# Macaron transformer block: routed expert passes around linear attention and feed-forward

A Trainium2 kernel in raw Bass, and a series of changes to it. Each change is traced through the code, then its result is given.

The kernel takes 2048 tokens in four groups through a routed expert pass, linear attention with a feed-forward part, and a second routed expert pass. Each expert pass runs over `NT` = 23 tiles of 128 rows: rows are fetched by DMA, `turn` transposes them into `bank[0]` or `bank[1]`, `take_x` copies them to `xT`, `up` fills a hidden bank, the scalar engine makes `hT`, `down` accumulates in `bank[4]` or `bank[5]`, and `take_y` evacuates that bank. The routing before each pass ranks tokens per expert with matmuls that accumulate in one PSUM bank, and the vector engine turns the ranks into slot positions and tile lists. The gpsimd engine issues the indirect gathers and scatters, and the sync engine loads expert weights and stores finished tiles. All five instruction streams are written by hand, so only counted semaphores such as `xg_T`, `xT_ready`, `h_ps`, `hT_ready`, `y_ps` and `y_ready` order one engine after another.

## The inputs

The reference program's inputs, by name, type and shape:

~~~text
L0_attn_x: float32 [4, 512, 128]
L0_attn_ln1_g: float32 [128]
L0_attn_ln1_b: float32 [128]
L0_attn_wq: float32 [128, 128]
L0_attn_wk: float32 [128, 128]
L0_attn_wv: float32 [128, 128]
L0_attn_wo: float32 [128, 128]
L0_attn_ln2_g: float32 [128]
L0_attn_ln2_b: float32 [128]
L0_attn_w1: float32 [128, 512]
L0_attn_w2: float32 [512, 128]
L0_ffn_router_W: float32 [128, 8]
L0_ffn_router_b: float32 [8]
L0_ffn_W1: float32 [8, 128, 512]
L0_ffn_b1: float32 [8, 512]
L0_ffn_W2: float32 [8, 512, 128]
L0_ffn_b2: float32 [8, 128]
~~~

## The kernel

This version passes the check below. Parts that the changes do not touch are left out, as marked.

~~~python
import numpy as np
import concourse.bass as bass
from concourse import mybir
from contextlib import ExitStack
P = 128
D = 128
B = 4
S = 512
TOK = B * S
T = TOK // P
GT = S // P
NG = T // GT
NE = 8
F = 512
FC = F // P
H = 16
DH = D // H
LEVELS = 256
HALF = LEVELS // 2
NT = (TOK + NE * (P - 1)) // P
NV = NG * NE
TPE = TOK // P
TPE_BITS = TPE.bit_length() - 1
UPTO = [(S * (g + 1) + NE * (P - 1)) // P for g in range(NG)]
BACK = {17: (0, 1), 18: (2, 3), 20: (4, 5), 21: (6, 7)}
PICKED = 2 * GT
PARTS = 2
NV1 = PARTS * NE
SURE = (TOK - S - NE * (P - 1) + P - 1) // P
CODES = NE * TPE + 1
ALIGNED = 32
MEAN_AT, RSTD_AT, TOK_AT, LG_AT = D, D + 1, D + 2, D + 4
PW = LG_AT + NE
FILL = CODES * P * PW // P
UNROLL = 8
RING = 4
FIRST = 3
LEAD = 4
AHEAD = UNROLL + 2
UNPACED, STEP, PACED_BACK = 5, 1.53, 2
FILL_AT, FILL_PARTS = 10, 4
ROWS_BY_ACT = 4
ROWS_BY_POOL = 3
POOL_ROWS = 2
W2_BY_ACT = 3
H1_BY_POOL = 2
WARM_START, WARM_FRONT, WARM_ROUTE, WARM_GATHER, WARM_STEP, WARM_TAIL = 14, 6, 16, 14, 6, 10
EPS = 1e-5
MAGIC = 1.5 * 2.0 ** 23
W1_AT, B1_AT, B2_AT, W2_AT, EW = 0, F, F + FC, F + FC + D, F + FC + D + FC * D
CW = W2_AT
def bc(ap, shape):
    return ap.broadcast_to(list(shape))
def macaron_kernel(nc, x_d, g1_d, b1_d, wq_d, wk_d, wv_d, wo_d, g2_d, b2_d, w1_d, w2_d,
# ... lines 55 to 57 left out
    ALU, ACT, AX = mybir.AluOpType, mybir.ActivationFunctionType, mybir.AxisListType.X
    x_v = x_d.rearrange("b (p j) d -> p b j d", j=GT)
    xn_scr = nc.dram_tensor("xn_scratch", [TOK, D], f32, kind="Internal").ap()
    xn_scr_v = xn_scr.rearrange("(b p j) d -> p b j d", b=NG, j=GT)
    slot_scr = nc.dram_tensor("slot_scratch", [NT * P, D], f32, kind="Internal").ap()
    slot_scr_v = slot_scr.rearrange("(k p) d -> p k d", p=P)
    row_scr = nc.dram_tensor("row_scratch", [CODES * P, PW], f32, kind="Internal").ap()
# ... lines 65 to 68 left out
    with ctx:
        def sb(name, shape, dt=f32):
            return ctx.enter_context(nc.sbuf_tensor(name, shape, dt))
        def sem(name):
            return ctx.enter_context(nc.semaphore(name))
# ... lines 74 to 176 left out
        bank = [ctx.enter_context(nc.psum_tensor(f"bank{i}", [P, 512], f32)) for i in range(8)]
# ... lines 178 to 287 left out
        PICKS = [[(0, 2), (2, 2)], [(g, 1) for g in range(NG)]]
        def picks(m, g=NG - 1):
            return m * len(PICKS[0]) + 1 + [first + n > g for first, n in PICKS[m]].index(True)
        LN = [(kind, b) for kind in ("m0", "l", "m1") for b in range(B)]
        LN_AT = {k: i + 1 for i, k in enumerate(LN)}
        def uses(ahead):
            return len(range(ahead, NT, UNROLL))
        class Tile:
            def __init__(self, k):
                self.k, self.parity, self.slot = k, k % 2, k % RING
                self.ahead, self.round = k % UNROLL, k // UNROLL
        def load_list(eng, table, most):
            return nc.values_load_multi_w_load_instructions(
                table, [eng.engine], min_val=0, max_val=most,
                skip_runtime_bounds_check_because="the engine that makes the table clamps all of it to this range")[1]
        def within(value, most):
            return nc.s_assert_within(value, min_val=0, max_val=most, skip_runtime_bounds_check_because=
                                      "codes are clamped to 0 to 128, and 128 is taken as 127")
        def expert_of(code):
            return within(within(code - (code >> (TPE_BITS + 3)), NE * TPE - 1) >> TPE_BITS, NE - 1)
        def load_rows(eng, t, code):
            eng.dma_start(Xp[:, t.ahead, :], row_scr_v[bass.ds(code, 1), :, :].squeeze(0)).then_inc(xp_in[t.ahead], 16)
        def group_of(k):
            return [k < n for n in UPTO].index(True)
        def tiles_of(g):
            return UPTO[g] - (UPTO[g - 1] if g else 0)
        def load_w2(eng, experts):
            for e in experts:
                eng.dma_start(ew[:, e, W2_AT:EW].rearrange("p (c d) -> p c d", d=D),
                              ew2_d[e, :, :].rearrange("(c p) d -> p c d", p=P)).then_inc(w2_in, 16)
        def up_bank(k, c):
            return bank[6] if k + 1 == NT and c >= FC // 2 else bank[2 + k % 2]
        def xn_bank(m, g):
            return 0 if m else g % 2
        def hidden_bank(c):
            return bank[(2, 3, 4, 1)[c]]
        def row_bank(b, j):
            return bank[(7, 6, 1, 3)[j]] if b + 1 == B else bank[6 + b % 2]
        def logits_bank(m, g):
            return 5 if m or g < 2 else 6
        block = ctx.enter_context(nc.Block(no_gpsimd_drain=True))
        @block.sync
        def _(sp):
            for g in range(NG):
                sp.dma_start(x[:, g * GT:(g + 1) * GT, :], x_v[:, g, :, :]).then_inc(x_in[g], 16)
            sp.dma_start(rb[:, :], rb_d.unsqueeze(0).broadcast_to([P, NE])).then_inc(rb_in, 16)
            sp.dma_start(eb1r[:, :], eb1_d.rearrange("e (c p) -> (e c) p", p=P)).then_inc(eb_in, 16)
            sp.dma_start(ew[:, :, B2_AT:W2_AT], eb2_d.unsqueeze(0).broadcast_to([P, NE, D])).then_inc(ew_in, 16)
            sp.dma_start(ew[:, :, W1_AT:W1_AT + F], ew1_d.rearrange("e p f -> p e f")).then_inc(ew_in, 16)
            load_w2(sp, range(NE - W2_BY_ACT))
# ... lines 338 to 341 left out
            def load_weights(t, e):
                sp.dma_start(ewc[t.ahead], ew[:, bass.ds(e, 1), 0:CW].squeeze(1)).then_inc(ewc_in[t.ahead], 16)
            def store_slots(k):
                sp.dma_start(slot_scr_v[:, k, :], ysb[:, k, :]).then_inc(y_stored[group_of(k)], 16)
            sp.wait_ge(whole_ready, 1)
            codes = load_list(sp, codei[0:1, 0:NT], NE * TPE - 1)
            sp.wait_ge(ew_in, 16 * 2)
            sp.wait_ge(ebias_ready, 1)
            for k in range(NT):
                t = Tile(k)
                if k == 1:
                    sp.wait_ge(g_in[0], 16)
                if k >= FIRST:
                    sp.wait_ge(xg_T, max(1, k - LEAD))
                if k >= UNROLL:
                    sp.wait_ge(y_ready, 1 + k - UNROLL)
                    store_slots(k - UNROLL)
                load_weights(t, expert_of(codes[k]))
            for n, k in enumerate(range(NT - UNROLL, NT)):
                sp.wait_ge(y_ready, 1 + k)
                store_slots(k)
                for out, src in attention_weights[2 * n:2 * n + 2]:
                    sp.dma_start(out, src).then_inc(w_in, 16)
            sp.wait_ge(fill_ready, FILL_PARTS)
            sp.wait_ge(yb_in[NG - 1], 16 * GT)
            for at in range(0, FILL, T * D):
                n = min(T * D, FILL - at)
                sp.dma_start(row_fill_v[:, at:at + n], xn[:, :, :].rearrange("p t d -> p (t d)")[:, 0:n]).then_inc(fill_done, 16)
            sp.wait_ge(list_ready, 1)
            first = load_list(sp, lists[0:1, 1, 0:FIRST], NE - 1)
            sp.wait_ge(b2_halved, 1)
            for k in range(FIRST):
                load_weights(Tile(k), first[k])
            sp.wait_ge(codes_ready, 1)
            codes = load_list(sp, lists[0:1, 0, 0:NT], CODES - 1)
            for k in range(FIRST, NT):
# ... lines 378 to 383 left out
                if k >= UNROLL:
                    sp.wait_ge(out_done[t.ahead], 16 * t.round)
                    load_rows(sp, t, codes[k])
                    sp.wait_ge(o_ready, 1 + k - UNROLL)
                sp.wait_ge(xg_T, NT + max(1, k - LEAD))
                load_weights(t, expert_of(codes[k]))
            for u in range(UNROLL):
                sp.wait_ge(out_done[u], 16 * uses(u))
        @block.gpsimd
        def _(pool):
            chain = [0]
            def link(ins):
                chain[0] += 1
                ins.then_inc(pool_chain, 1)
                pool.wait_ge(pool_chain, chain[0])
            g = nc.gpsimd
            g.memset(ident[:, :], 0.0).then_inc(pool_chain, 1)
            g.memset(ones_bf[:, :], 1.0).then_inc(pool_chain, 1)
            g.memset(bmask[:, :, :], 1.0).then_inc(pool_chain, 1)
            g.memset(hmask[:, :], 1.0).then_inc(pool_chain, 1)
            g.memset(before[:, :], 1.0).then_inc(pool_chain, 1)
            g.memset(avg[:, :], 1.0 / D).then_inc(pool_chain, 1)
            g.memset(sel_end[:, :, :], 1.0).then_inc(pool_chain, 1)
# ... lines 407 to 415 left out
            g.memset(mhalf[:, :, :], -0.5).then_inc(const_ready, 1)
            pool.wait_ge(pool_chain, chain[0])
            g.affine_select(out=ident[:, :], in_=ident[:, :], compare_op=ALU.not_equal, fill=1.0, base=0,
                            pattern=[[-1, P]], channel_multiplier=1).then_inc(const_ready, 1)
# ... lines 420 to 423 left out
            def where(t, op, base, pattern, p, fill):
                return g.affine_select(out=t, in_=t, compare_op=op, fill=fill, base=base, pattern=pattern,
                                       channel_multiplier=p)
# ... lines 427 to 436 left out
            def step_selectors():
                link(where(sel_step[:, :, :], ALU.not_equal, -NE * (NG - 1), [[NE, NG], [-1, NE]], 1, -1.0))
                link(where(sel_step[:, :, 0:NE - 1], ALU.not_equal, -NE * NG - 1, [[NE, NG], [-1, NE - 1]], 1, 1.0))
                where(sel_step[:, :, NE - 1:NE], ALU.not_equal, -NE * (NG - 1), [[NE, NG], [0, 1]], 1, 1.0
                      ).then_inc(const_ready, 1)
# ... lines 442 to 447 left out
            def normaliser(at):
# ... lines 449 to 454 left out
                if kind == "m1":
                    pool.wait_ge(pool_chain, chain[0])
                    g.tensor_tensor(out=v, in0=vin[:, a, :, 0:1], in1=mhalf[:, :, 0:1], op=ALU.pow).then_inc(rstd_ready, 1)
                    return
                if kind == "l":
                    g.tensor_scalar(nmean[:, a, :, :], mv[:, ts, 0:1], -1.0, None, ALU.mult).then_inc(pool_chain, 1)
                    chain[0] += 1
                    pool.wait_ge(pool_chain, chain[0])
                    link(g.tensor_tensor(out=rstd[:, ts, 0:1], in0=vin[:, a, :, 0:1], in1=mhalf[:, :, 0:1], op=ALU.pow))
                    g.tensor_tensor(out=shift[:, ts, 0:1], in0=rstd[:, ts, 0:1], in1=nmean[:, a, :, :],
                                    op=ALU.mult).then_inc(rstd_ready, 1)
                    return
                pool.wait_ge(pool_chain, chain[0])
                g.tensor_tensor(out=rstd[:, ts, 0:1], in0=vin[:, a, :, 0:1], in1=mhalf[:, :, 0:1], op=ALU.pow
                                ).then_inc(rstd_ready, 1)
            end_selectors()
            pool.wait_ge(const_ready, 2)
            for n in range(NG):
                first_rstd(n)
# ... lines 474 to 489 left out
            last.then_inc(xn_by_pool, 1)
            pool.wait_ge(rf_ready, 1)
            for t in range(T - ROWS_BY_ACT - ROWS_BY_POOL, T - ROWS_BY_ACT):
                g.tensor_scalar(inr[:, t, :], rowid[:, :], rf[:, t:t + 1], token1[:, t:t + 1], ALU.is_equal, ALU.mult
                                ).then_inc(inr_by_pool, 1)
            for m_, pat in ((bmask[:, :, :], [[-DH, H], [0, DH]]), (hmask[:, :], [[-DH, H]])):
                link(g.affine_select(out=m_, in_=m_, compare_op=ALU.is_ge, fill=0.0, base=0,
                                     pattern=pat, channel_multiplier=1))
                g.affine_select(out=m_, in_=m_, compare_op=ALU.is_ge, fill=0.0, base=DH - 1,
                                pattern=[[-s_, n_] for s_, n_ in pat], channel_multiplier=-1).then_inc(const_ready, 1)
            g.memset(pay[:, :, TOK_AT + 1:LG_AT], 0.0).then_inc(pay_ready, 1)
            g.iota(pay[:, :, TOK_AT:TOK_AT + 1].bitcast(i32).squeeze(2).rearrange("p (b j) -> p b j", j=GT),
                   [[S, NG], [1, GT]], base=0, channel_multiplier=GT).then_inc(pay_ready, 1)
            g.memset(vx[:, :, :, D:D + 1], 1.0).then_inc(ones_ready, 1)
            def paced(n):
                half = max(0, int(STEP * n)) - 1
                pool.wait_ge(xg_T, GT + half // 2)
                if half % 2:
                    pool.wait_ge(h_ps, GT - 1 + half // 2)
            def move_rows():
                def gather(k):
                    g.indirect_dma_start(out=Xg[:, k % UNROLL, :], out_offset=None, in_=xn_scr,
                                         in_offset=bass.IndirectOffsetOnAxis(ap=srcu[:, k:k + 1], axis=0)
                                         ).then_inc(g_in[k % UNROLL], 16)
                for b in range(NG):
                    pool.wait_ge(xn_stored[b], 16)
                pool.wait_ge(src_ready, 1)
                for k in range(NT):
                    if k >= UNPACED:
                        paced(k - UNPACED)
                    gather(k)
                    if FILL_AT <= k < FILL_AT + FILL_PARTS:
                        ts = slice((k - FILL_AT) * GT, (k - FILL_AT + 1) * GT)
                        g.memset(xn[:, ts, :], 1.0).then_inc(fill_ready, 1)
                pool.wait_ge(posu_ready, 1)
            def bring_back(group, j):
                t = group * GT + j
                if j == 0:
                    pool.wait_ge(y_stored[group], 16 * tiles_of(group))
                if group < PACED_BACK:
                    paced(NT - UNPACED + t)
                elif group + 1 < NG:
                    pool.wait_ge(y_ready, min(NT - 1, UPTO[group] + 1 + j))
                g.indirect_dma_start(out=Yg[:, t, :], out_offset=None, in_=slot_scr[0:UPTO[group] * P, :],
                                     in_offset=bass.IndirectOffsetOnAxis(ap=posu[:, t:t + 1], axis=0)
                                     ).then_inc(yb_in[group], 16)
            def first_rows(b):
                pool.wait_ge(a_ready, b + 1)
                pool.wait_ge(h1T_ps, b - 1)
                for t in range(b * GT, b * GT + H1_BY_POOL):
                    last = g.tensor_scalar(h1[:, b % 2, t % GT, :], x[:, t, :], rstd[:, t, 1:2], shift[:, t, 1:2],
                                           ALU.mult, ALU.add)
                last.then_inc(h1_by_pool, 1)
            def second_rows(b):
                pool.wait_ge(rstd_ready, LN_AT["l", b])
                if b == 0:
                    pool.wait_ge(h1T_ps, 3)
                else:
                    pool.wait_ge(h2T_ps, b - 1)
                for t in range(b * GT, (b + 1) * GT):
                    last = g.tensor_scalar(h1[:, b % 2, t % GT, :], xi[:, t, :], rstd[:, t, 0:1], shift[:, t, 0:1],
                                           ALU.mult, ALU.add)
                last.then_inc(h2_by_pool, 1)
            def residuals(b):
                if b % 2 == 0:
                    pool.wait_ge(h2_by_pool, 1 + b // 2)
                else:
                    pool.wait_ge(h2_ready, 1 + b // 2)
                g.tensor_tensor(out=xi[:, b * GT:(b + 1) * GT, :], in0=xi[:, b * GT:(b + 1) * GT, :],
                                in1=x[:, b * GT:(b + 1) * GT, :], op=ALU.add).then_inc(res_ready, 1)
            def scatter_rows(b, part=range(GT)):
                pool.wait_ge(pos_ready, b + 1)
                for j in part:
                    t = b * GT + j
                    g.indirect_dma_start(out=row_scr, out_offset=bass.IndirectOffsetOnAxis(ap=posu1[:, t:t + 1], axis=0),
                                         in_=pay[:, t, :], in_offset=None).then_inc(scattered[b], 16)
            def store_rows():
                for k in range(NT):
                    t = Tile(k)
                    pool.wait_ge(o_ready, k + 1)
                    g.indirect_dma_start(
                        out=out_rows, in_=ysb[:, k, :], in_offset=None, bounds_check=TOK - 1, oob_is_err=False,
                        out_offset=bass.IndirectOffsetOnAxis(ap=Xp[:, t.ahead, TOK_AT:TOK_AT + 1].bitcast(u32), axis=0)
                        ).then_inc(out_done[t.ahead], 16)
            move_rows()
            for b in range(B):
                for j in range(GT):
                    bring_back(b, j)
            pool.wait_ge(w_in, 16 * 10)
            g.tensor_scalar(gb[:, 2:4], gb[:, 2:4], 10.0, None, ALU.mult).then_inc(gb_ready, 1)
            first_rows(2)
            g.tensor_scalar(ew[:, :, B1_AT:W2_AT], ew[:, :, B1_AT:W2_AT], 0.5, None, ALU.mult).then_inc(b2_halved, 1)
            first_rows(3)
            normaliser(LN_AT["l", 0] - 1)
            second_rows(0)
# ... lines 585 to 592 left out
            residuals(B - 1)
            pool.wait_ge(fill_done, 16 * len(range(0, FILL, T * D)))
            for b in range(1, B):
                ahead_of = GT // 2 if b + 1 < B else 1
# ... lines 597 to 602 left out
        def _(act):
            A = nc.scalar.activation
            def take_xn(m, g):
                act.wait_ge(xnT_ps, m * NG + g + 1)
                A(xnT[:, g * GT:(g + 1) * GT, :], bank[xn_bank(m, g)][:, :], ACT.Copy).then_inc(xnT_ready, 1)
            def take_last_xn():
                for n, bk in enumerate((0, 4)):
                    act.wait_ge(xnT_ps, 2 * NG + n)
                    A(xnT[:, T - GT + 2 * n:T - GT + 2 * n + 2, :], bank[bk][:, 2 * n * P:(2 * n + 2) * P], ACT.Copy
                      ).then_inc(xnT_ready, 1)
            def exponentials():
                act.wait_ge(lg_ready, picks(0))
                A(ex[:, :, :], lg[:, :, :], ACT.Exp).then_inc(ex_ready, 1)
            def chances(k):
                t = Tile(k)
                act.wait_ge(xp_in[t.ahead], 16 * (1 + t.round))
                A(ex1[:, t.ahead, :], Xp[:, t.ahead, LG_AT:PW], ACT.Exp).then_inc(ex1_ready, 1)
            def experts(m):
                for k in range(NT):
                    t = Tile(k)
                    if k + 1 < NT:
                        act.wait_ge(h_ps, m * (NT - 1) + 1 + t.k)
                    for c in range(FC):
                        if k + 1 == NT and c % 2 == 0:
                            act.wait_ge(last_ps, m * FC // 2 + 1 + c // 2)
                        last = A(hT[:, t.slot, c * P:(c + 1) * P], up_bank(k, c)[:, c * P:(c + 1) * P],
                                 ACT.Relu, scale=0.5 if m else 1.0, bias=ewc[t.ahead][:, B1_AT + c:B1_AT + c + 1])
                    last.then_inc(hT_ready, 1)
                    if m == 1:
                        chances(k)
                    elif k == 19:
                        guess_rstd(0)
                    elif k == 20:
                        normal1(0, range(2))
                    elif k == 21:
                        normal1(0, range(2, GT))
            def normal1(b, part=range(GT)):
                act.wait_ge(a_ready, b + 1)
                for j in part:
                    t = b * GT + j
                    last = A(h1[:, b % 2, j, :], x[:, t, :], ACT.Identity, scale=rstd[:, t, 1:2], bias=shift[:, t, 1:2])
                if part[-1] == GT - 1:
                    last.then_inc(h1_ready, 1)
            def guess_rstd(b):
                ts = slice(b * GT, (b + 1) * GT)
                act.wait_ge(a_var, 2 * (b + 1))
                A(alog[:, ts, :], avar[:, ts, :], ACT.Ln).then_inc(a_log, 1)
                act.wait_ge(a_log, b + 1)
                A(aguess[:, ts, :], alog[:, ts, :], ACT.Exp, scale=-0.5).then_inc(a_guess, 1)
            def renormalise(g):
                act.wait_ge(shift_ready, g + 1)
                for t in range(g * GT, (g + 1) * GT):
                    last = A(xn[:, t, :], x[:, t, :], ACT.Identity, scale=rstd[:, t, 0:1], bias=shift[:, t, 0:1])
                last.then_inc(xn_ready, 1)
# ... lines 657 to 686 left out
            experts(0)
            act.wait_ge(w_in, 16 * 10)
            act.wait_ge(ones_ready, 1)
            def norm1(b):
                act.wait_ge(h1T_ps, b + 1)
                A(h1T[:, b % 2, :], bank[0][:, :], ACT.Identity, scale=gb[:, 0:1], bias=gb[:, 1:2]
                  ).then_inc(h1T_ready, 1)
            def attention_input(b):
                act.wait_ge(a_ready, b + 1)
                for t in range(b * GT, (b + 1) * GT):
                    last = A(xi[:, t, :], x[:, t, :], ACT.Identity, scale=rstd[:, t, 0:1], bias=shift[:, t, 0:1])
                last.then_inc(xi_ready, 1)
# ... lines 699 to 712 left out
            def normal2(b):
                act.wait_ge(rstd_ready, LN_AT["l", b])
                for t in range(b * GT, (b + 1) * GT):
                    last = A(h1[:, b % 2, t % GT, :], xi[:, t, :], ACT.Identity, scale=rstd[:, t, 0:1], bias=shift[:, t, 0:1])
                last.then_inc(h2_ready, 1)
# ... lines 718 to 723 left out
            def lookup(b, chunks=range(FC)):
                for c in chunks:
                    act.wait_ge(level_ready, b * FC + c + 1)
                    A(actT[:, b % 2, c, :], level[:, c, :], ACT.Gelu_apprx_tanh, scale=0.1).then_inc(act_ready, 1)
            def take_att(b):
                act.wait_ge(attT_ps, b + 1)
                A(attT[:, b % 2, :], bank[1][:, :], ACT.Copy).then_inc(attT_ready, 1)
# ... lines 731 to 778 left out
        def _(pe):
            mm = nc.tensor.matmul
            def keep_warm(n):
                for _ in range(n):
                    mm(bank[2][:, :], ones_bf[:, :], bc(ones_bf[:, :].unsqueeze(1), [P, 4, P]), start=True, stop=True)
# ... lines 784 to 820 left out
                for j in range(GT):
                    last = mm(bank[logits_bank(m, g)][:, (at + j) * NE:(at + j + 1) * NE], xnT[:, g * GT + j, :], rwc[:, :], start=True, stop=True)
                last.then_inc(logits_ps, 1)
            def ranks():
                R = bank[3]
                pe.wait_ge(oh_ready, picks(0, 0))
                pe.wait_ge(const_ready, 10)
                mm(bank[5][0:NV, 0:1], whole[:, :], ones_v[0:1, 0:1], start=True, stop=False, skip_group_check=True)
                mm(bank[5][0:NV, 2:4], ident[0:NV, 0:NV], add_step[:, :], start=False, stop=False, skip_group_check=True)
                def spread(t):
                    return mm(R[:, (t + 1) * NE:T * NE], ones_bf[:, :], bc(oh[:, t, :].unsqueeze(1), [P, T - 1 - t, NE]),
                              start=False, stop=t == T - 2, skip_group_check=True)
                mm(R[:, 0:T * NE], ones_bf[0:1, :], bc(ecapb[0:1, 0, :].unsqueeze(1), [1, T, NE]),
                   start=True, stop=False, skip_group_check=True)
                mm(R[:, 0:PICKED * NE], before[:, :], oh[:, 0:PICKED, :], start=False, stop=False, skip_group_check=True)
                for t in range(PICKED):
                    spread(t)
                keep_warm(1)
                pe.wait_ge(oh_ready, picks(0))
                mm(bank[4][:, 4:5], oh[:, :, :].rearrange("p t e -> p (t e)"), ones_bf[:, 0:1], start=True, stop=True
                   ).then_inc(hits_ps, 1)
                mm(bank[6][:, 0:NT], ones_v[0:1, :], tileid[0:1, :], start=True, stop=False, skip_group_check=True)
                mm(R[:, PICKED * NE:T * NE], before[:, :], oh[:, PICKED:T, :], start=False, stop=False,
                   skip_group_check=True)
                spread(PICKED)
                spread(PICKED + 1)
                pe.wait_ge(sums_ready, 1)
                pe.wait_ge(hits_ready, 1)
                mm(bank[5][0:NV, 0:1], sums[:, :, :].rearrange("p g e -> p (g e)"), hits[:, :], start=False, stop=True,
                   skip_group_check=True).then_inc(counts_ps, 1)
                for t in range(PICKED + 2, T - 1):
                    last = spread(t)
                last.then_inc(rank_ps, 1)
            def tile_list():
                pe.wait_ge(tcol_ready, 1)
                mm(bank[5][0:NV, 2:3], sel_end[:, :, :].rearrange("v g e -> v (g e)"), tcol[:, :],
                   start=False, stop=True, skip_group_check=True)
                mm(bank[5][0:NV, 3:4], sel_step[:, :, :].rearrange("v g e -> v (g e)"), tcol[:, :],
                   start=False, stop=True, skip_group_check=True).then_inc(steps_ps, 1)
                keep_warm(1)
                pe.wait_ge(inv_ready, 1)
                mm(bank[6][:, 0:NT], ones_v[0:NV - 1, :], inv[0:NV - 1, :], start=False, stop=True,
                   skip_group_check=True).then_inc(code_ps, 1)
            def ranks1(b):
                ts = slice(b * GT, (b + 1) * GT)
                R = bank[5][:, GT * NE:2 * GT * NE]
# ... lines 867 to 874 left out
                if b == NG - 1:
                    mm(bank[6][:, NT:NT + 1], oh[:, :, :].rearrange("p t e -> p (t e)"), ones_bf[:, 0:1],
                       start=False, stop=True, skip_group_check=True).then_inc(hits_ps, 1)
                mm(R, ones_bf[0:1, :], ecapb[0:1, :, :], start=True, stop=False, skip_group_check=True)
                mm(R, before[:, :], oh[:, ts, :], start=False, stop=False, skip_group_check=True)
# ... lines 880 to 888 left out
            def tile_list1():
                first = NG - PARTS
                pe.wait_ge(hits_ready, 2)
                mm(bank[4][0:NV1, 0:1], sums[:, 0:PARTS, :].rearrange("p g e -> p (g e)"), hits[:, :],
                   start=False, stop=True, skip_group_check=True).then_inc(counts_ps, 1)
                keep_warm(2)
                pe.wait_ge(tcol_ready, 2)
                mm(bank[4][0:NV1, 2:3], sel_end[0:NV1, first:NG, :].rearrange("v g e -> v (g e)"), tcol1[:, :],
                   start=False, stop=True, skip_group_check=True)
                mm(bank[4][0:NV1, 3:4], sel_step[0:NV1, first:NG, :].rearrange("v g e -> v (g e)"), tcol1[:, :],
                   start=False, stop=True, skip_group_check=True).then_inc(steps_ps, 1)
                keep_warm(2)
                pe.wait_ge(inv_ready, 2)
                mm(bank[6][:, 0:NT], ones_v[0:NV1 - 1, :], inv1[0:NV1 - 1, :], start=False, stop=True,
                   skip_group_check=True).then_inc(code_ps, 1)
            def sources():
                pe.wait_ge(inq_ready, 1)
# ... lines 906 to 914 left out
            def turn_first():
                pe.wait_ge(h1_ready, 1)
                for j in range(GT):
                    last = nc.tensor.transpose(bank[0][:, j * P:(j + 1) * P], h1[:, 0, j, :], ident[:, :])
                last.then_inc(h1T_ps, 1)
            def experts(m, e):
                def turn(k):
                    t = Tile(k)
                    if m == 0:
                        pe.wait_ge(g_in[t.ahead], 16 * (1 + t.round))
                    else:
                        pe.wait_ge(xg_ready, t.k + 1)
                    nc.tensor.transpose(bank[t.parity][:, 0:P], Xg[:, t.ahead, :], ident[:, :]).then_inc(xg_T, 1)
                def up(k):
                    t = Tile(k)
                    pe.wait_ge(ewc_in[t.ahead], 16 * (m * uses(t.ahead) + 1 + t.round))
                    pe.wait_ge(xT_ready, m * NT + 1 + t.k)
                    for c in range(FC):
                        last = mm(up_bank(k, c)[:, c * P:(c + 1) * P], ewc[t.ahead][:, c * P:(c + 1) * P],
                                  xT[:, t.slot, :], start=True, stop=True)
                        if k + 1 == NT and c % 2 == 1:
                            last.then_inc(last_ps, 1)
                    if k + 1 < NT:
                        last.then_inc(h_ps, 1)
                def down(k):
                    t = Tile(k)
                    pe.wait_ge(hT_ready, m * NT + 1 + t.k)
                    if m == 0 and k == 0:
                        pe.wait_ge(w2_in, 16 * NE)
                    if k + 1 == NT:
                        pe.wait_ge(o_ready if m else y_ready, t.k - 1)
                    for c in range(FC):
                        last = mm(bank[4 + t.parity][:, 0:D], hT[:, t.slot, c * P:(c + 1) * P],
                                  ew[:, bass.ds(e[k], 1), W2_AT + c * D:W2_AT + (c + 1) * D].squeeze(1), start=c == 0, stop=c == FC - 1)
                    last.then_inc(y_ps, 1)
                turn(0)
                keep_warm(2 if m else 1)
                up(0)
                turn(1)
                for k in range(NT):
                    if k + 2 < NT:
                        turn(k + 2)
                    if k + 1 < NT:
                        up(k + 1)
                    if m == 0 and k + 1 == NT:
                        turn_first()
                    down(k)
            turn_xn(0, 0)
            pe.wait_ge(rw_in, 16)
            mm(bank[4][:, 0:NE], avg[:, :], rw[:, :], start=True, stop=True).then_inc(rwmean_ps, 1)
            turn_xn(0, 1)
            for g in range(NG):
                if g + 2 < NG:
# ... lines 968 to 971 left out
                if g == 1:
                    pe.wait_ge(eb_in, 16)
                    nc.tensor.transpose(bank[7][:, 0:NE * FC], eb1r[:, :], ident[0:NE * FC, 0:NE * FC]).then_inc(eb1_T, 1)
            ranks()
            tile_list()
# ... lines 977 to 981 left out
            experts(0, e)
            pe.wait_ge(w_in, 16 * 10)
            keep_warm(2)
            def turn1(b):
# ... lines 986 to 1004 left out
            def queries(b):
                if b >= 1:
                    pe.wait_ge(q_out, b)
                mm(bank[2][:, :], wq[:, :], h1T[:, b % 2, :], start=True, stop=True).then_inc(q_ps, 1)
# ... lines 1009 to 1025 left out
            def turn_att(b):
                pe.wait_ge(att_ready, b + 1)
                for j in range(GT):
                    last = nc.tensor.transpose(bank[1][:, j * P:(j + 1) * P], att[:, b % 2, j, :], ident[:, :])
                last.then_inc(attT_ps, 1)
# ... lines 1031 to 1115 left out
        def _(dve):
            chain = [0]
            v = nc.vector
            def link(ins):
                chain[0] += 1
                ins.then_inc(dve_chain, 1)
                dve.wait_ge(dve_chain, chain[0])
            def later(ins):
                chain[0] += 1
                ins.then_inc(dve_chain, 1)
                return chain[0]
# ... lines 1127 to 1157 left out
            def gates():
                dve.wait_ge(ex_ready, 1)
                link(v.tensor_reduce(psum_e[:, :], ex[:, :, :], AX, ALU.add))
                link(v.reciprocal(gate[:, :], psum_e[:, :]))
                link(v.tensor_scalar(gate[:, :], gate[:, :], 0.5, None, ALU.mult))
            def row_hits(tiles):
                for t in tiles:
                    v.tensor_scalar(inr[:, t, :], rowid[:, :], rf[:, t:t + 1], token1[:, t:t + 1],
                                    ALU.is_equal, ALU.mult).then_inc(inr_ready, 1)
            def first_shift(g):
                ts = slice(g * GT, (g + 1) * GT)
                dve.wait_ge(rstd_ready, g + 1)
                v.scalar_tensor_tensor(out=shift[:, ts, 0:1], in0=rstd[:, ts, 0:1], scalar=-1.0, in1=mv[:, ts, 0:1],
                                       op0=ALU.mult, op1=ALU.mult).then_inc(shift_ready, 1)
            def list_sources():
                dve.wait_ge(src_ps, 1)
                v.tensor_scalar(srcu[:, :], bank[4][:, 0:NT], 1.0, 0.0, ALU.subtract, ALU.max).then_inc(src_ready, 1)
            def route():
                dve.wait_ge(oh_ready, picks(0))
                dve.wait_ge(const_ready, 11)
                dve.wait_ge(hits_ps, 1)
                v.tensor_copy(hits[:, :], bank[4][:, 4:5]).then_inc(hits_ready, 1)
                dve.wait_ge(counts_ps, 1)
                v.tensor_scalar(tcol[:, :], bank[5][0:NV, 0:1], MAGIC, MAGIC, ALU.add, ALU.subtract).then_inc(tcol_ready, 1)
                dve.wait_ge(rank_ps, 1)
                R = bank[3]
                link(v.tensor_tensor(out=v3[:, :, :], in0=R[:, 0:T * NE].rearrange("p (t e) -> p t e", e=NE),
                                     in1=oh[:, :, :], op=ALU.mult))
                pos_done = later(v.tensor_reduce(pos[:, :], v3[:, :, :], AX, ALU.add))
                dve.wait_ge(steps_ps, 1)
                v.tensor_scalar(inv[:, :], tileid[0:NV, :], bank[5][0:NV, 2:3], bank[5][0:NV, 3:4], ALU.is_ge, ALU.mult
                                ).then_inc(inv_ready, 1)
                dve.wait_ge(dve_chain, pos_done)
                link(v.tensor_scalar(qf[:, :], pos[:, :], 1.0 / P, -0.498046875, ALU.mult, ALU.add))
                qf_done = later(v.tensor_scalar(qf[:, :], qf[:, :], MAGIC, MAGIC, ALU.add, ALU.subtract))
                dve.wait_ge(dve_chain, qf_done)
                v.scalar_tensor_tensor(out=rf[:, :], in0=qf[:, :], scalar=-float(P), in1=pos[:, :],
                                       op0=ALU.mult, op1=ALU.add).then_inc(rf_ready, 1)
                dve.wait_ge(rf_ready, 1)
                row_hits(range(2))
                dve.wait_ge(code_ps, 1)
                v.tensor_scalar(codei[:, :], bank[6][:, 0:NT], NE * TPE - 1.0, None, ALU.min).then_inc(whole_ready, 1)
                dve.wait_ge(whole_ready, 1)
                v.tensor_scalar(eid[:, :], codei[:, :], TPE_BITS, None, ALU.arith_shift_right).then_inc(eid_ready, 1)
                v.tensor_tensor(out=inq[:, :, :], in0=bc(bank[6][:, 0:NT].unsqueeze(1), [P, T, NT]),
                                in1=bc(qf[:, :].unsqueeze(2), [P, T, NT]), op=ALU.is_equal).then_inc(inq_ready, 1)
                row_hits(range(2, T - ROWS_BY_ACT - ROWS_BY_POOL))
                list_sources()
# ... lines 1206 to 1208 left out
                v.scalar_tensor_tensor(out=posu[:, :], in0=ktok[:, :], scalar=float(P), in1=rf[:, :],
                                       op0=ALU.mult, op1=ALU.add).then_inc(posu_ready, 1)
                gates()
            def place(b):
                ts = slice(b * GT, (b + 1) * GT)
                R = bank[5][:, GT * NE:2 * GT * NE].rearrange("p (t e) -> p t e", e=NE)
                dve.wait_ge(rank1_ps, b + 1)
                link(v.tensor_tensor(out=v3[:, ts, :], in0=R, in1=oh[:, ts, :], op=ALU.mult))
                with nc.allow_low_precision(reason="a sum of one whole number below 2 to the 14 and zeros"):
                    v.tensor_reduce(posu1[:, ts], v3[:, ts, :], AX, ALU.add).then_inc(pos_ready, 1)
                if b + 1 < NG:
                    with nc.allow_low_precision(reason="sums of up to 16 ones"):
                        v.tensor_reduce(ohsum[:, :], oh[:, 0:(b + 1) * GT, :].rearrange("p t e -> p e t"), AX, ALU.add
                                        ).then_inc(ohsum_ready, 1)
            def take_hits():
                dve.wait_ge(hits_ps, 2)
                v.tensor_copy(hits[:, :], bank[6][:, NT:NT + 1]).then_inc(hits_ready, 1)
            def list_tiles():
# ... lines 1227 to 1233 left out
                v.tensor_scalar(lists[:, 1, 0:NT], codei[:, :], TPE_BITS, None, ALU.arith_shift_right).then_inc(list_ready, 1)
                v.tensor_scalar(lists[:, 0, 0:NT], bank[6][:, 0:NT], CODES - 1.0, None, ALU.min).then_inc(codes_ready, 1)
            def experts(m):
                def take_x(k):
                    t = Tile(k)
                    dve.wait_ge(xg_T, m * NT + 1 + t.k)
                    v.tensor_copy(xT[:, t.slot, :], bank[t.parity][:, 0:P]).then_inc(xT_ready, 1)
                def take_y(k):
                    t = Tile(k)
                    dve.wait_ge(y_ps, m * NT + 1 + t.k)
                    if m == 0:
                        v.tensor_tensor(out=ysb[:, t.k, :], in0=bank[4 + t.parity][:, 0:D],
                                        in1=ewc[t.ahead][:, B2_AT:W2_AT], op=ALU.add).then_inc(y_ready, 1)
                    else:
                        dve.wait_ge(dve_chain, rest_done[k])
                        v.scalar_tensor_tensor(out=ysb[:, k, :], in0=bank[4 + t.parity][:, 0:D],
                                               scalar=gate1[:, k:k + 1], in1=ysb[:, k, :], op0=ALU.mult, op1=ALU.add
                                               ).then_inc(o_ready, 1)
                def normal(k):
                    t = Tile(k)
                    dve.wait_ge(xp_in[t.ahead], 16 * (1 + t.round))
                    if k >= UNROLL:
                        dve.wait_ge(xg_T, NT + 1 + k - UNROLL)
                    v.tensor_scalar(Xg[:, t.ahead, :], Xp[:, t.ahead, 0:D], Xp[:, t.ahead, MEAN_AT:MEAN_AT + 1],
                                    Xp[:, t.ahead, RSTD_AT:RSTD_AT + 1], ALU.subtract, ALU.mult).then_inc(xg_ready, 1)
                rest_done = {}
                def rest_of_rows(k):
                    t = Tile(k)
                    dve.wait_ge(ex1_ready, k + 1)
                    link(v.tensor_reduce(sum1[:, k:k + 1], ex1[:, t.ahead, :], AX, ALU.add))
                    link(v.reciprocal(gate1[:, k:k + 1], sum1[:, k:k + 1]))
                    rest_done[k] = later(v.scalar_tensor_tensor(
                        out=ysb[:, k, :], in0=ewc[t.ahead][:, B2_AT:W2_AT], scalar=gate1[:, k:k + 1],
                        in1=Xp[:, t.ahead, 0:D], op0=ALU.mult, op1=ALU.add))
                if m == 1:
                    normal(0)
                take_x(0)
                if m == 1:
                    normal(1)
                take_x(1)
                if m == 1:
                    normal(2)
                for k in range(NT):
                    if m == 1 and k + 3 < NT:
                        normal(k + 3)
                    if k + 2 < NT:
                        take_x(k + 2)
                    if m == 1:
                        rest_of_rows(k)
                    take_y(k)
                    if m == 0 and k == 19:
                        finish_rstd(0)
                    if m == 0 and k in BACK:
                        take_back(BACK[k])
            def take_back(tiles):
                g = tiles[0] // GT
                if tiles[0] % GT == 0:
# ... lines 1291 to 1307 left out
            def first_statistics(b):
                for j in range(GT):
                    last = v.bn_stats(stat[:, j, :], x[:, b * GT + j, :])
                link(last)
                first_variances(b)
            def finish_rstd(b):
# ... lines 1314 to 1320 left out
                v.scalar_tensor_tensor(out=shift[:, ts, :], in0=rstd[:, ts, :], scalar=-1.0,
                                       in1=bc(mv[:, ts, 0:1], [P, GT, 2]), op0=ALU.mult, op1=ALU.mult).then_inc(a_ready, 1)
            def combine(g):
                dve.wait_ge(yb_in[g], 16 * GT)
# ... lines 1325 to 1328 left out
            def begin0(g):
                dve.wait_ge(x_in[g], 16)
                statistics("m0", g, x)
# ... lines 1332 to 1355 left out
            def phi(dst, e, r, done):
                v.scalar_tensor_tensor(out=dst, in0=e, scalar=1.0, in1=r, op0=ALU.min, op1=ALU.add).then_inc(done, 1)
# ... lines 1358 to 1363 left out
            def phi_k(b):
                s = b % 2
                dve.wait_ge(k_out, b + 1)
                phi(phik[:, s, :, :], ek[:, s, :, :], rk[:, s, :, :], phik_ready)
            def phi_q(b):
                s = b % 2
                dve.wait_ge(q_out, b + 1)
                phi(phiq[:, s, :], eq[:, s, :], rq[:, s, :], phiq_ready)
# ... lines 1372 to 1401 left out
            def begin2(b):
                dve.wait_ge(x2_ready, b + 1)
                statistics("l", b, xi)
# ... lines 1405 to 1481 left out
_INS = ['L0_attn_x', 'L0_attn_ln1_g', 'L0_attn_ln1_b', 'L0_attn_wq', 'L0_attn_wk', 'L0_attn_wv', 'L0_attn_wo',
        'L0_attn_ln2_g', 'L0_attn_ln2_b', 'L0_attn_w1', 'L0_attn_w2', 'L0_ffn_router_W', 'L0_ffn_router_b',
        'L0_ffn_W1', 'L0_ffn_b1', 'L0_ffn_W2', 'L0_ffn_b2']
_OUTS = [((B, S, D), 'float32')]
def kernel(**inputs):
# ... lines 1487 to 1492 left out
    for name in _INS:
        a = _np.ascontiguousarray(inputs[name])
        arrays[f"in_{name}_dram"] = a
        args.append(nc.dram_tensor(f"in_{name}_dram", a.shape, _mybir.dt.from_np(a.dtype), kind="ExternalInput").ap())
    for i, (shape, dtype) in enumerate(_OUTS):
        dt = _mybir.dt.from_np(_np.dtype(dtype))
        args.append(nc.dram_tensor(f"out_{i}_dram", shape, dt, kind="ExternalOutput").ap())
# ... lines 1500 to 1504 left out
~~~

## The check

Each version is built for the chip and then run in the instruction-level simulator with its race detector on. The run must end, and the outputs must be finite and agree with the reference within bounds. A version can fail by a data race (a PSUM bank conflict among them), a semaphore race, a deadlock, NaN or inf, wrong values, a read of memory that it has not written, or a refusal by the build. The simulator fills memory that was never written with NaN and refuses most reads of bytes that still belong to an earlier tile.

## Change 1, to the kernel above

~~~diff
--- before.py
+++ after.py
@@ -38,6 +38,7 @@
 LEAD = 4
 AHEAD = UNROLL + 2
 UNPACED, STEP, PACED_BACK = 5, 1.53, 2
+DEEP = 4
 FILL_AT, FILL_PARTS = 10, 4
 ROWS_BY_ACT = 4
 ROWS_BY_POOL = 3
@@ -316,7 +317,10 @@
                 eng.dma_start(ew[:, e, W2_AT:EW].rearrange("p (c d) -> p c d", d=D),
                               ew2_d[e, :, :].rearrange("(c p) d -> p c d", p=P)).then_inc(w2_in, 16)
         def up_bank(k, c):
-            return bank[6] if k + 1 == NT and c >= FC // 2 else bank[2 + k % 2]
+            return bank[6] if k + 1 == NT and c >= FC // 2 else bank[(2, 3, 7)[k % 3]]
+        def ups_before_down(m, k):
+            first = k + 2 if m == 0 and k > DEEP else k + 1
+            return range(first, min(NT, k + (3 if m == 0 and k >= DEEP else 2)))
         def xn_bank(m, g):
             return 0 if m else g % 2
         def hidden_bank(c):
@@ -630,11 +634,11 @@
                     last.then_inc(hT_ready, 1)
                     if m == 1:
                         chances(k)
-                    elif k == 19:
+                    elif k == NT - 3:
                         guess_rstd(0)
-                    elif k == 20:
+                    elif k == NT - 2:
                         normal1(0, range(2))
-                    elif k == 21:
+                    elif k == NT - 1:
                         normal1(0, range(2, GT))
             def normal1(b, part=range(GT)):
                 act.wait_ge(a_ready, b + 1)
@@ -941,7 +945,7 @@
                     pe.wait_ge(hT_ready, m * NT + 1 + t.k)
                     if m == 0 and k == 0:
                         pe.wait_ge(w2_in, 16 * NE)
-                    if k + 1 == NT:
+                    if k + 3 - 2 * m >= NT:
                         pe.wait_ge(o_ready if m else y_ready, t.k - 1)
                     for c in range(FC):
                         last = mm(bank[4 + t.parity][:, 0:D], hT[:, t.slot, c * P:(c + 1) * P],
@@ -952,10 +956,17 @@
                 up(0)
                 turn(1)
                 for k in range(NT):
-                    if k + 2 < NT:
+                    if m == 0 and k == DEEP:
                         turn(k + 2)
-                    if k + 1 < NT:
-                        up(k + 1)
+                    for n in ups_before_down(m, k):
+                        if m == 0 and k >= DEEP:
+                            up(n)
+                            if n + 2 < NT:
+                                turn(n + 2)
+                        else:
+                            if n + 1 < NT:
+                                turn(n + 1)
+                            up(n)
                     if m == 0 and k + 1 == NT:
                         turn_first()
                     down(k)
@@ -1276,8 +1287,12 @@
                 for k in range(NT):
                     if m == 1 and k + 3 < NT:
                         normal(k + 3)
-                    if k + 2 < NT:
+                    if m == 0 and k == DEEP:
                         take_x(k + 2)
+                    for n in ups_before_down(m, k):
+                        to = n + (2 if m == 0 and k >= DEEP else 1)
+                        if to < NT:
+                            take_x(to)
                     if m == 1:
                         rest_of_rows(k)
                     take_y(k)
~~~

The change rotates `up_bank` through `bank[2]`, `bank[3]` and `bank[7]`, runs `up` two tiles and `turn` four tiles ahead in the first expert pass from `DEEP`, and moves three activation steps later. Two things are to be checked: whether every `down(k)` overwrites `bank[4 + t.parity]` only after `take_y(k - 2)` has read it, and whether `up(n)` overwrites its bank only after the previous tile's `hT` is made.

`take_y(k)` reads `bank[4 + t.parity]`. In the first pass `if k + 3 - 2 * m >= NT` is true only for `k` of 20 or more, so earlier `down(k)` have no `y_ready` wait. From `k` = 4 their order after the vector engine comes from `up(k + 2)`, which awaits `take_x(k + 2)`.

In iteration 4 the vector engine issues `take_x(6)`, `take_x(7)`, `take_x(8)`, then `take_y(4)`. `down(5)` is safe, since `up(7)` awaits `take_x(7)`, which follows `take_y(3)`. `down(6)` follows `up(8)`, which awaits `take_x(8)`, one instruction ahead of `take_y(4)`. The weights of tile 8 were loaded after `y_ready` 1 only, and `hT_ready` 7 rests on `up(6)`. Nothing puts `down(6)` after `take_y(4)`, and both use `bank[4]`. The PSUM page of the Trainium skill states that two engines in one bank and quadrant collide without arbitration.

`up(n)` refills the bank of tile n - 3 after `down(n - 3)`, which waited for that tile's `hT_ready`; this place holds. The write to `bank[4]` races with the read.

Verdict: it fails with a data race.

Result: the version failed with a data race.

~~~text
PsumBankConflict: PSUM bank conflict (core 0): PE WRITE(bank4) and the earlier DVE READ(bank4) both use PSUM bank 4, partitions 0-31, and nothing orders them: the earlier instruction is DVE instruction #98 and engine PE is only synchronized with DVE instructions through #97. Two engines may not access one 2048-byte PSUM bank within the same 32-partition quadrant at the same time, reads included and whether or not their bytes overlap (here partitions 0-127 on DVE and 0-127 on PE): the bank is one single-ported RAM per partition and the hardware does not arbitrate. On trn2 the NEFF runs to completion and NRT reports TRAINIUM_NC_ERROR_TYPE_PSUM_COLLISION (NRT_EXEC_COMPLETED_WITH_ERR, code 1004), a colliding read can return corrupted data and a colliding Activation or DVE write is mostly dropped; measured for every pairing of a PE write, an Activation read or write and a DVE read or write in one block, clean across quadrants and across banks. Order the two with a semaphore wait, or put them on different banks. (neuron-cc's scheduler fences such pairs, in a pass concourse does not run; Tile serializes the accesses to each PSUM bank.)
[cut]
~~~

## Change 2, to the kernel above

This one passes the check and is taken as given; a later change starts from it.

~~~diff
--- before.py
+++ after.py
@@ -38,6 +38,7 @@
 LEAD = 4
 AHEAD = UNROLL + 2
 UNPACED, STEP, PACED_BACK = 5, 1.53, 2
+DEEP = 4
 FILL_AT, FILL_PARTS = 10, 4
 ROWS_BY_ACT = 4
 ROWS_BY_POOL = 3
@@ -316,7 +317,10 @@
                 eng.dma_start(ew[:, e, W2_AT:EW].rearrange("p (c d) -> p c d", d=D),
                               ew2_d[e, :, :].rearrange("(c p) d -> p c d", p=P)).then_inc(w2_in, 16)
         def up_bank(k, c):
-            return bank[6] if k + 1 == NT and c >= FC // 2 else bank[2 + k % 2]
+            return bank[6] if k + 1 == NT and c >= FC // 2 else bank[(2, 3, 7)[k % 3]]
+        def ups_before_down(m, k):
+            first = k + 2 if m == 0 and k > DEEP else k + 1
+            return range(first, min(NT, k + (3 if m == 0 and k >= DEEP else 2)))
         def xn_bank(m, g):
             return 0 if m else g % 2
         def hidden_bank(c):
@@ -630,11 +634,11 @@
                     last.then_inc(hT_ready, 1)
                     if m == 1:
                         chances(k)
-                    elif k == 19:
+                    elif k == NT - 3:
                         guess_rstd(0)
-                    elif k == 20:
+                    elif k == NT - 2:
                         normal1(0, range(2))
-                    elif k == 21:
+                    elif k == NT - 1:
                         normal1(0, range(2, GT))
             def normal1(b, part=range(GT)):
                 act.wait_ge(a_ready, b + 1)
@@ -827,29 +831,24 @@
                 pe.wait_ge(const_ready, 10)
                 mm(bank[5][0:NV, 0:1], whole[:, :], ones_v[0:1, 0:1], start=True, stop=False, skip_group_check=True)
                 mm(bank[5][0:NV, 2:4], ident[0:NV, 0:NV], add_step[:, :], start=False, stop=False, skip_group_check=True)
-                def spread(t):
-                    return mm(R[:, (t + 1) * NE:T * NE], ones_bf[:, :], bc(oh[:, t, :].unsqueeze(1), [P, T - 1 - t, NE]),
-                              start=False, stop=t == T - 2, skip_group_check=True)
-                mm(R[:, 0:T * NE], ones_bf[0:1, :], bc(ecapb[0:1, 0, :].unsqueeze(1), [1, T, NE]),
-                   start=True, stop=False, skip_group_check=True)
-                mm(R[:, 0:PICKED * NE], before[:, :], oh[:, 0:PICKED, :], start=False, stop=False, skip_group_check=True)
-                for t in range(PICKED):
-                    spread(t)
-                keep_warm(1)
                 pe.wait_ge(oh_ready, picks(0))
                 mm(bank[4][:, 4:5], oh[:, :, :].rearrange("p t e -> p (t e)"), ones_bf[:, 0:1], start=True, stop=True
                    ).then_inc(hits_ps, 1)
                 mm(bank[6][:, 0:NT], ones_v[0:1, :], tileid[0:1, :], start=True, stop=False, skip_group_check=True)
-                mm(R[:, PICKED * NE:T * NE], before[:, :], oh[:, PICKED:T, :], start=False, stop=False,
-                   skip_group_check=True)
-                spread(PICKED)
-                spread(PICKED + 1)
+                def spread(t):
+                    return bc(oh[:, t, :].unsqueeze(1), [P, T - 1 - t, NE])
+                mm(R[:, 0:T * NE], ones_bf[0:1, :], bc(ecapb[0:1, 0, :].unsqueeze(1), [1, T, NE]),
+                   start=True, stop=False, skip_group_check=True)
+                mm(R[:, NE:T * NE], ones_bf[:, :], spread(0), start=False, stop=False, skip_group_check=True)
+                mm(R[:, 0:NE], before[:, :], oh[:, 0, :], start=False, stop=False, skip_group_check=True)
+                mm(R[:, NE:T * NE], before[:, :], oh[:, 1:T, :], start=False, stop=False, skip_group_check=True)
                 pe.wait_ge(sums_ready, 1)
                 pe.wait_ge(hits_ready, 1)
                 mm(bank[5][0:NV, 0:1], sums[:, :, :].rearrange("p g e -> p (g e)"), hits[:, :], start=False, stop=True,
                    skip_group_check=True).then_inc(counts_ps, 1)
-                for t in range(PICKED + 2, T - 1):
-                    last = spread(t)
+                for t in range(1, T - 1):
+                    last = mm(R[:, (t + 1) * NE:T * NE], ones_bf[:, :], spread(t),
+                              start=False, stop=t == T - 2, skip_group_check=True)
                 last.then_inc(rank_ps, 1)
             def tile_list():
                 pe.wait_ge(tcol_ready, 1)
@@ -941,7 +940,7 @@
                     pe.wait_ge(hT_ready, m * NT + 1 + t.k)
                     if m == 0 and k == 0:
                         pe.wait_ge(w2_in, 16 * NE)
-                    if k + 1 == NT:
+                    if k >= (NT - 1 if m else DEEP):
                         pe.wait_ge(o_ready if m else y_ready, t.k - 1)
                     for c in range(FC):
                         last = mm(bank[4 + t.parity][:, 0:D], hT[:, t.slot, c * P:(c + 1) * P],
@@ -952,10 +951,17 @@
                 up(0)
                 turn(1)
                 for k in range(NT):
-                    if k + 2 < NT:
+                    if m == 0 and k == DEEP:
                         turn(k + 2)
-                    if k + 1 < NT:
-                        up(k + 1)
+                    for n in ups_before_down(m, k):
+                        if m == 0 and k >= DEEP:
+                            up(n)
+                            if n + 2 < NT:
+                                turn(n + 2)
+                        else:
+                            if n + 1 < NT:
+                                turn(n + 1)
+                            up(n)
                     if m == 0 and k + 1 == NT:
                         turn_first()
                     down(k)
@@ -1276,8 +1282,12 @@
                 for k in range(NT):
                     if m == 1 and k + 3 < NT:
                         normal(k + 3)
-                    if k + 2 < NT:
+                    if m == 0 and k == DEEP:
                         take_x(k + 2)
+                    for n in ups_before_down(m, k):
+                        to = n + (2 if m == 0 and k >= DEEP else 1)
+                        if to < NT:
+                            take_x(to)
                     if m == 1:
                         rest_of_rows(k)
                     take_y(k)
~~~

## Change 3, on top of change 2

~~~diff
--- before.py
+++ after.py
@@ -831,24 +831,29 @@
                 pe.wait_ge(const_ready, 10)
                 mm(bank[5][0:NV, 0:1], whole[:, :], ones_v[0:1, 0:1], start=True, stop=False, skip_group_check=True)
                 mm(bank[5][0:NV, 2:4], ident[0:NV, 0:NV], add_step[:, :], start=False, stop=False, skip_group_check=True)
+                def spread(t):
+                    return mm(R[:, (t + 1) * NE:T * NE], ones_bf[:, :], bc(oh[:, t, :].unsqueeze(1), [P, T - 1 - t, NE]),
+                              start=False, stop=t == T - 2, skip_group_check=True)
+                mm(R[:, 0:T * NE], ones_bf[0:1, :], bc(ecapb[0:1, 0, :].unsqueeze(1), [1, T, NE]),
+                   start=True, stop=False, skip_group_check=True)
+                mm(R[:, 0:PICKED * NE], before[:, :], oh[:, 0:PICKED, :], start=False, stop=False, skip_group_check=True)
+                for t in range(PICKED):
+                    spread(t)
+                keep_warm(1)
                 pe.wait_ge(oh_ready, picks(0))
                 mm(bank[4][:, 4:5], oh[:, :, :].rearrange("p t e -> p (t e)"), ones_bf[:, 0:1], start=True, stop=True
                    ).then_inc(hits_ps, 1)
                 mm(bank[6][:, 0:NT], ones_v[0:1, :], tileid[0:1, :], start=True, stop=False, skip_group_check=True)
-                def spread(t):
-                    return bc(oh[:, t, :].unsqueeze(1), [P, T - 1 - t, NE])
-                mm(R[:, 0:T * NE], ones_bf[0:1, :], bc(ecapb[0:1, 0, :].unsqueeze(1), [1, T, NE]),
-                   start=True, stop=False, skip_group_check=True)
-                mm(R[:, NE:T * NE], ones_bf[:, :], spread(0), start=False, stop=False, skip_group_check=True)
-                mm(R[:, 0:NE], before[:, :], oh[:, 0, :], start=False, stop=False, skip_group_check=True)
-                mm(R[:, NE:T * NE], before[:, :], oh[:, 1:T, :], start=False, stop=False, skip_group_check=True)
+                mm(R[:, PICKED * NE:T * NE], before[:, :], oh[:, PICKED:T, :], start=False, stop=False,
+                   skip_group_check=True)
+                spread(PICKED)
+                spread(PICKED + 1)
                 pe.wait_ge(sums_ready, 1)
                 pe.wait_ge(hits_ready, 1)
                 mm(bank[5][0:NV, 0:1], sums[:, :, :].rearrange("p g e -> p (g e)"), hits[:, :], start=False, stop=True,
                    skip_group_check=True).then_inc(counts_ps, 1)
-                for t in range(1, T - 1):
-                    last = mm(R[:, (t + 1) * NE:T * NE], ones_bf[:, :], spread(t),
-                              start=False, stop=t == T - 2, skip_group_check=True)
+                for t in range(PICKED + 2, T - 1):
+                    last = spread(t)
                 last.then_inc(rank_ps, 1)
             def tile_list():
                 pe.wait_ge(tcol_ready, 1)
~~~

The change puts back the two-stage order of `ranks`, which starts on the first `PICKED` tiles before all of `oh` is ready, and keeps the deeper expert pipeline. Two things are to be checked: whether `picks(0, 0)` covers every `oh` column read before the second `oh_ready` wait, and whether the `start=False` matmuls give each block of `bank[3]` all its terms before `rank_ps`.

`PICKS[0]` is `[(0, 2), (2, 2)]`, so `picks(0, 0)` is 1, the entry for groups 0 and 1. With `GT` = 4 these are tiles 0 to 7. Up to the second wait `ranks` reads `oh[:, 0:PICKED, :]` and, through `spread(t)`, `oh[:, t, :]` for `t` in `range(PICKED)`, and `PICKED` is 8. No later column is read there. The reads of whole `oh` and of `oh[:, PICKED:T, :]` follow the wait for `picks(0)`, which is 2.

The `ecapb` matmul with `start=True` covers all 128 columns of `R`, so their written bits are set and each `start=False` matmul adds. `before` reaches blocks 0 to 7 in the first stage and 8 to 15 in the second. `spread(t)` adds to blocks t + 1 to 15 for t from 0 to 7, then 8 and 9, then 10 to 14, so block j gets j such terms. The `start=True` matmuls in between write `bank[2]`, `bank[4]` and `bank[6]` and clear only those banks. Matmuls complete in program order, and `spread(14)` carries `rank_ps`, so every block is whole by then.

Verdict: it passes the check.

Result: the version passed the check.

## Change 4, on top of change 3

~~~diff
--- before.py
+++ after.py
@@ -1194,12 +1194,11 @@
                 R = bank[3]
                 link(v.tensor_tensor(out=v3[:, :, :], in0=R[:, 0:T * NE].rearrange("p (t e) -> p t e", e=NE),
                                      in1=oh[:, :, :], op=ALU.mult))
-                pos_done = later(v.tensor_reduce(pos[:, :], v3[:, :, :], AX, ALU.add))
+                link(v.tensor_reduce(pos[:, :], v3[:, :, :], AX, ALU.add))
+                link(v.tensor_scalar(qf[:, :], pos[:, :], 1.0 / P, -0.498046875, ALU.mult, ALU.add))
                 dve.wait_ge(steps_ps, 1)
                 v.tensor_scalar(inv[:, :], tileid[0:NV, :], bank[5][0:NV, 2:3], bank[5][0:NV, 3:4], ALU.is_ge, ALU.mult
                                 ).then_inc(inv_ready, 1)
-                dve.wait_ge(dve_chain, pos_done)
-                link(v.tensor_scalar(qf[:, :], pos[:, :], 1.0 / P, -0.498046875, ALU.mult, ALU.add))
                 qf_done = later(v.tensor_scalar(qf[:, :], qf[:, :], MAGIC, MAGIC, ALU.add, ALU.subtract))
                 dve.wait_ge(dve_chain, qf_done)
                 v.scalar_tensor_tensor(out=rf[:, :], in0=qf[:, :], scalar=-float(P), in1=pos[:, :],
@@ -1287,12 +1286,8 @@
                 for k in range(NT):
                     if m == 1 and k + 3 < NT:
                         normal(k + 3)
-                    if m == 0 and k == DEEP:
+                    if k + 2 < NT:
                         take_x(k + 2)
-                    for n in ups_before_down(m, k):
-                        to = n + (2 if m == 0 and k >= DEEP else 1)
-                        if to < NT:
-                            take_x(to)
                     if m == 1:
                         rest_of_rows(k)
                     take_y(k)
~~~

The change computes the first `qf` before the `steps_ps` wait and returns `take_x` to two tiles ahead of `take_y`, leaving the tensor engine's order alone. Two things are to be checked: whether every `xT_ready` count awaited by `up(k + 2)` can be reached before `down(k)` is issued, and whether nothing that produces `steps_ps` depends on `inv` or later vector work.

The vector engine now issues `take_x(k + 2)` between `take_y(k - 1)` and `take_y(k)`. `take_x(k + 2)` awaits `turn(k + 2)`. From iteration 6 that stands in iteration k - 2; in iteration 5 `turn(7)` is one iteration back, and in iteration 4 `turn(6)` comes first. `take_y(k - 1)` awaits `down(k - 1)`, which closes the tensor engine's previous iteration. Both precede `up(k + 2)`, so its count arrives before `down(k)`. The stop after `take_y(17)` holds `take_x(20)` until `yb_in[0]`. Group 0's `paced` asks for at most `xg_T` 19 and `h_ps` 18, while `turn(21)` and `up(19)` are issued by iteration 17, so `up(20)` is released too. `finish_rstd(0)` after `take_y(19)` stands ahead of `take_x(22)`; `guess_rstd(0)` follows the `hT` of tile 20, whose `up(20)` stands in iteration 18.

`steps_ps` is raised in `tile_list`, right after `ranks()`, whose last matmul raises the `rank_ps` that the vector engine has already passed. `tile_list` first awaits `tcol_ready`, and `tcol` is written before that `rank_ps` wait. Its wait on `inv_ready` follows the matmul carrying `steps_ps`. No later vector work is needed, and the two `link` calls now ahead of `inv` order `pos` and `qf`.

Verdict: it passes the check.

Result: the version passed the check.

## Change 5, to the kernel above

~~~diff
--- before.py
+++ after.py
@@ -1183,12 +1183,11 @@
                 R = bank[3]
                 link(v.tensor_tensor(out=v3[:, :, :], in0=R[:, 0:T * NE].rearrange("p (t e) -> p t e", e=NE),
                                      in1=oh[:, :, :], op=ALU.mult))
-                pos_done = later(v.tensor_reduce(pos[:, :], v3[:, :, :], AX, ALU.add))
+                link(v.tensor_reduce(pos[:, :], v3[:, :, :], AX, ALU.add))
+                link(v.tensor_scalar(qf[:, :], pos[:, :], 1.0 / P, -0.498046875, ALU.mult, ALU.add))
                 dve.wait_ge(steps_ps, 1)
                 v.tensor_scalar(inv[:, :], tileid[0:NV, :], bank[5][0:NV, 2:3], bank[5][0:NV, 3:4], ALU.is_ge, ALU.mult
                                 ).then_inc(inv_ready, 1)
-                dve.wait_ge(dve_chain, pos_done)
-                link(v.tensor_scalar(qf[:, :], pos[:, :], 1.0 / P, -0.498046875, ALU.mult, ALU.add))
                 qf_done = later(v.tensor_scalar(qf[:, :], qf[:, :], MAGIC, MAGIC, ALU.add, ALU.subtract))
                 dve.wait_ge(dve_chain, qf_done)
                 v.scalar_tensor_tensor(out=rf[:, :], in0=qf[:, :], scalar=-float(P), in1=pos[:, :],
~~~

The change links the reduction into `pos` and the first computation of `qf` ahead of the `steps_ps` wait and of `inv`. Two things are to be checked: whether each read of `pos` and `qf` still follows its write through `dve_chain`, and whether the tensor engine can signal `steps_ps` without anything the vector engine produces after that wait.

`link` adds one to `chain[0]`, attaches that increment to its instruction and waits on `dve_chain` for the new count. The reduction into `pos` is linked, so `pos` is complete when the first `qf` instruction reads it. That instruction is linked as well, so the in-place step with `MAGIC` reads a complete `qf`. The count of that step is `qf_done`, and `dve.wait_ge(dve_chain, qf_done)` stands before `rf`, which reads `qf` and `pos`, and before `inq`. `inv` raises `inv_ready` and not `dve_chain`, so its place between them disturbs no count. Every read follows its write.

`steps_ps` is raised by the second matmul of `tile_list`, which first waits only for `tcol_ready` 1. The vector engine writes `tcol` before `dve.wait_ge(rank_ps, 1)`. `ranks()` stands directly before `tile_list()`, and its last matmul raises `rank_ps`, so once the vector engine is past that wait no wait of `ranks` is open. The tensor engine waits for `inv_ready` only after `steps_ps` is on its way. The signal needs nothing from later vector work.

Verdict: it passes the check.

Result: the version passed the check.

## Change 6, on top of change 5

~~~diff
--- before.py
+++ after.py
@@ -37,7 +37,7 @@
 FIRST = 3
 LEAD = 4
 AHEAD = UNROLL + 2
-UNPACED, STEP, PACED_BACK = 5, 1.53, 2
+UNPACED, STEP, PACED_BACK, BACK_AT, LAST_HALF = 5, 1.75, 2, 20, 36
 FILL_AT, FILL_PARTS = 10, 4
 ROWS_BY_ACT = 4
 ROWS_BY_POOL = 3
@@ -502,10 +502,10 @@
                    [[S, NG], [1, GT]], base=0, channel_multiplier=GT).then_inc(pay_ready, 1)
             g.memset(vx[:, :, :, D:D + 1], 1.0).then_inc(ones_ready, 1)
             def paced(n):
-                half = max(0, int(STEP * n)) - 1
-                pool.wait_ge(xg_T, GT + half // 2)
+                half = min(max(0, int(STEP * n)) - 1, LAST_HALF)
+                pool.wait_ge(xg_T, GT - 1 + half // 2)
                 if half % 2:
-                    pool.wait_ge(h_ps, GT - 1 + half // 2)
+                    pool.wait_ge(h_ps, GT - 2 + half // 2)
             def move_rows():
                 def gather(k):
                     g.indirect_dma_start(out=Xg[:, k % UNROLL, :], out_offset=None, in_=xn_scr,
@@ -515,19 +515,22 @@
                     pool.wait_ge(xn_stored[b], 16)
                 pool.wait_ge(src_ready, 1)
                 for k in range(NT):
+                    if k == BACK_AT:
+                        pool.wait_ge(posu_ready, 1)
+                        for j in range(GT):
+                            bring_back(0, j)
                     if k >= UNPACED:
-                        paced(k - UNPACED)
+                        paced(k - UNPACED + (GT if k >= BACK_AT else 0))
                     gather(k)
                     if FILL_AT <= k < FILL_AT + FILL_PARTS:
                         ts = slice((k - FILL_AT) * GT, (k - FILL_AT + 1) * GT)
                         g.memset(xn[:, ts, :], 1.0).then_inc(fill_ready, 1)
-                pool.wait_ge(posu_ready, 1)
             def bring_back(group, j):
                 t = group * GT + j
                 if j == 0:
                     pool.wait_ge(y_stored[group], 16 * tiles_of(group))
                 if group < PACED_BACK:
-                    paced(NT - UNPACED + t)
+                    paced((NT if group else BACK_AT) - UNPACED + t)
                 elif group + 1 < NG:
                     pool.wait_ge(y_ready, min(NT - 1, UPTO[group] + 1 + j))
                 g.indirect_dma_start(out=Yg[:, t, :], out_offset=None, in_=slot_scr[0:UPTO[group] * P, :],
@@ -572,7 +575,7 @@
                         out_offset=bass.IndirectOffsetOnAxis(ap=Xp[:, t.ahead, TOK_AT:TOK_AT + 1].bitcast(u32), axis=0)
                         ).then_inc(out_done[t.ahead], 16)
             move_rows()
-            for b in range(B):
+            for b in range(1, B):
                 for j in range(GT):
                     bring_back(b, j)
             pool.wait_ge(w_in, 16 * 10)
~~~

The change issues the first group's `bring_back` before gather `BACK_AT`, and alters the pacing with a new `STEP`, lower counts and a cap. Two things are to be checked: whether `y_stored[0]` and every `paced` count can be reached using only gathers already issued, and whether each gather into `Xg[:, k % UNROLL, :]` still follows the `turn` that read that slot's previous tile.

Gathers 5 to 19 ask for at most k - 3 turns and k - 4 `up`s, all fed by earlier gathers. With gathers 0 to 19 issued, the tensor engine can finish iteration 17: `turn(19)`, `up(18)`, `down(17)`. That gives `xg_T` 20, `h_ps` 19 and `y_ready` 18, and the first `take_back` stands after `take_y(17)`. `y_stored[0]` needs 16 * 11, ending with `store_slots(10)`, which follows `xg_T` 14 and `y_ready` 11. `paced(15)` to `paced(18)` ask for at most `xg_T` 18 and `h_ps` 15. Gathers 20 to 22 use `paced(19)` to `paced(21)`, at most `xg_T` 20 and `h_ps` 19. For group 1 `LAST_HALF` holds `half` at 36, which is `xg_T` 21 of 23. Every count is within reach.

Gather k replaces tile k - 8 in its slot, and the `turn` of that tile is count k - 7 of `xg_T`. Gathers 8 to 22 await at least count k - 5: 5 for gather 8, 14 for gather 19, 20 for gather 22. The increment is attached to the transpose that reads the slot, so each overwrite follows the read.

Verdict: it passes the check.

Result: the version passed the check.
